# Expert FFN phase: the bias-and-relu of the hidden layer divided between VectorE and ScalarE, with separate PSUM tensors and semaphores per half

A Trainium2 kernel in raw Bass, reviewed for correctness before it was run.

## The reference

~~~python
import numpy as np
import jax
import jax.numpy as jnp
def _softmax(x, axis=-1):
    return jax.nn.softmax(x, axis=axis)
def _gelu(x):
    return jax.nn.gelu(x, approximate=True)
def _silu(x):
    return jax.nn.silu(x)
def _sigmoid(x):
    return jax.nn.sigmoid(x)
def _layernorm(x, axis=-1, eps=1e-05):
    m = jnp.mean(x, axis=axis, keepdims=True)
    v = jnp.var(x, axis=axis, keepdims=True)
    return (x - m) / jnp.sqrt(v + eps)
def _scatter_add(tgt, idx, src, axis=0):
    return tgt.at[idx].add(src)
def _segment_sum(src, seg, n):
    return jax.ops.segment_sum(src, seg, n)
kernel_name = 'mk_xattn_ffn_d1_seqx_r8_2e5a33'
def setup_inputs(seed: int=0):
    np.random.seed(seed)
    _w = jnp.asarray
    def _rec_inputs():
        import jax
        import jax.numpy as jnp
        _rk = jax.random.key(seed)
        x = 7.22e-05 + 1 * jax.random.normal(jax.random.fold_in(_rk, 1), (32, 128, 128), jnp.float32)
        _lenS = 128 - jax.random.randint(jax.random.fold_in(_rk, 7), (32,), 0, max(1, 128 // 4) + 1, jnp.int32)
        _lenS2 = 128 - jax.random.randint(jax.random.fold_in(_rk, 8), (32,), 0, max(1, 128 // 4) + 1, jnp.int32)
        _ctx_1024P = jax.random.normal(jax.random.fold_in(_rk, 11), (32, 16, 128), jnp.float32)
        _ctx_1024c = jax.random.dirichlet(jax.random.fold_in(_rk, 511), 0.3 * jnp.ones((16,), jnp.float32), (32, 128))
        _ctx_1024t = jnp.einsum('bsk,bkd->bsd', _ctx_1024c, _ctx_1024P)
        _ctx_1024t = _ctx_1024t * jax.lax.rsqrt(jnp.mean(jnp.square(_ctx_1024t)) + 1e-12) * 0.953939
        ctx_1024 = 4.13588e-05 + 0.999923 * (_ctx_1024t + 0.3 * jax.random.normal(jax.random.fold_in(_rk, 611), (32, 128, 128), jnp.float32))
        return (x, ctx_1024, _lenS2)
    x, ctx_1024, _lenS2 = _rec_inputs()
    def _L0_xattn_setup():
        import jax, jax.numpy as jnp
        import numpy as np
        import math
        NUM_HEADS = 16
        D_MODEL = 128
        BATCH = 4
        SEQ = 256
        NEG_INF = -1000000000.0
        key = jax.random.key(seed)
        ks = jax.random.split(key, 8)
        scale = 1.0 / math.sqrt(D_MODEL)
        return {'queries': jax.random.normal(ks[0], (BATCH, SEQ, D_MODEL), jnp.float32), 'keys': jax.random.normal(ks[1], (BATCH, SEQ, D_MODEL), jnp.float32), 'values': jax.random.normal(ks[2], (BATCH, SEQ, D_MODEL), jnp.float32), 'Wq': jax.random.normal(ks[3], (D_MODEL, D_MODEL), jnp.float32) * scale, 'Wk': jax.random.normal(ks[4], (D_MODEL, D_MODEL), jnp.float32) * scale, 'Wv': jax.random.normal(ks[5], (D_MODEL, D_MODEL), jnp.float32) * scale, 'Wo': jax.random.normal(ks[6], (D_MODEL, D_MODEL), jnp.float32) * scale, 'valid_lens': jax.random.randint(ks[7], (BATCH,), 1, SEQ + 1).astype(jnp.int64)}
    _L0_xattn_all = _L0_xattn_setup()
    _L0_xattn_in = {k: v for k, v in _L0_xattn_all.items() if k in ('Wq', 'Wk', 'Wv', 'Wo')}
    del _L0_xattn_all
    def _L0_ffn_setup():
        import jax, jax.numpy as jnp
        import numpy as np
        B, S, D, F, E = (1, 128, 128, 512, 8)
        EPS = 1e-05
        def _sublayer(xs, g, b, W1e, b1e, W2e, b2e):
            mu = jnp.mean(xs, axis=-1, keepdims=True)
            var = jnp.mean(jnp.square(xs - mu), axis=-1, keepdims=True)
            h = (xs - mu) * jax.lax.rsqrt(var + EPS) * g + b
            return xs + jax.nn.relu(h @ W1e.T + b1e) @ W2e.T + b2e
        key = jax.random.key(seed)
        ks = jax.random.split(key, 4)
        x = jax.random.normal(ks[0], (B, S, D), jnp.float32)
        centroids = jax.random.normal(ks[1], (E, D), jnp.float32) * 0.1
        gamma = jnp.ones((E, D), jnp.float32)
        beta = jnp.zeros((E, D), jnp.float32)
        W1 = jax.random.normal(ks[2], (E, F, D), jnp.float32) * 0.02
        b1 = jnp.zeros((E, F), jnp.float32)
        W2 = jax.random.normal(ks[3], (E, D, F), jnp.float32) * 0.02
        b2 = jnp.zeros((E, D), jnp.float32)
        return {'x': x, 'centroids': centroids, 'gamma': gamma, 'beta': beta, 'W1': W1, 'b1': b1, 'W2': W2, 'b2': b2}
    _L0_ffn_all = _L0_ffn_setup()
    _L0_ffn_in = {k: v for k, v in _L0_ffn_all.items() if k in ('centroids', 'gamma', 'beta', 'W1', 'b1', 'W2', 'b2')}
    del _L0_ffn_all
    return {'x': x, 'ctx_1024': ctx_1024, '_lenS2': _lenS2, 'L0_xattn_Wq': _L0_xattn_in['Wq'], 'L0_xattn_Wk': _L0_xattn_in['Wk'], 'L0_xattn_Wv': _L0_xattn_in['Wv'], 'L0_xattn_Wo': _L0_xattn_in['Wo'], 'L0_ffn_centroids': _L0_ffn_in['centroids'], 'L0_ffn_gamma': _L0_ffn_in['gamma'], 'L0_ffn_beta': _L0_ffn_in['beta'], 'L0_ffn_W1': _L0_ffn_in['W1'], 'L0_ffn_b1': _L0_ffn_in['b1'], 'L0_ffn_W2': _L0_ffn_in['W2'], 'L0_ffn_b2': _L0_ffn_in['b2']}
def reference(x, ctx_1024, _lenS2, L0_xattn_Wq, L0_xattn_Wk, L0_xattn_Wv, L0_xattn_Wo, L0_ffn_centroids, L0_ffn_gamma, L0_ffn_beta, L0_ffn_W1, L0_ffn_b1, L0_ffn_W2, L0_ffn_b2):
    import jax
    import jax.numpy as jnp
    def _L0_xattn_ref(queries, keys, values, Wq, Wk, Wv, Wo, valid_lens):
        import jax, jax.numpy as jnp
        import numpy as np
        import math
        NUM_HEADS = 16
        D_MODEL = 128
        BATCH = 4
        SEQ = 256
        NEG_INF = -1000000000.0
        B, S, D = queries.shape
        H = NUM_HEADS
        dh = D // H
        def split_heads(x, W):
            y = jnp.einsum('bsd,od->bso', x, W)
            return y.reshape(B, S, H, dh).transpose(0, 2, 1, 3)
        q = split_heads(queries, Wq)
        k = split_heads(keys, Wk)
        v = split_heads(values, Wv)
        scores = jnp.einsum('bhqd,bhkd->bhqk', q, k) / math.sqrt(dh)
        mask = jnp.arange(S)[None, None, None, :] >= valid_lens[:, None, None, None]
        scores = jnp.where(mask, NEG_INF, scores)
        attn = jax.nn.softmax(scores, axis=-1)
        out = jnp.einsum('bhqk,bhkd->bhqd', attn, v)
        out = out.transpose(0, 2, 1, 3).reshape(B, S, D)
        return jnp.einsum('bsd,od->bso', out, Wo)
    def _L0_ffn_ref(x, centroids, gamma, beta, W1, b1, W2, b2):
        import jax, jax.numpy as jnp
        import numpy as np
        B, S, D, F, E = (1, 128, 128, 512, 8)
        EPS = 1e-05
        def _sublayer(xs, g, b, W1e, b1e, W2e, b2e):
            mu = jnp.mean(xs, axis=-1, keepdims=True)
            var = jnp.mean(jnp.square(xs - mu), axis=-1, keepdims=True)
            h = (xs - mu) * jax.lax.rsqrt(var + EPS) * g + b
            return xs + jax.nn.relu(h @ W1e.T + b1e) @ W2e.T + b2e
        feats = x.reshape(-1, x.shape[-1])
        scores = jax.lax.stop_gradient(feats @ centroids.T)
        expert = jnp.argmax(scores, axis=1)
        onehot = jax.nn.one_hot(expert, E, dtype=feats.dtype)
        alpha = jax.nn.sigmoid(jnp.sum(feats * centroids[expert], axis=-1, keepdims=True))
        ys = jax.vmap(_sublayer, in_axes=(None, 0, 0, 0, 0, 0, 0))(feats, gamma, beta, W1, b1, W2, b2)
        y = jnp.einsum('te,etd->td', onehot, ys)
        out = alpha * y + (1.0 - alpha) * feats
        return out.reshape(x.shape)
    x = x + _L0_xattn_ref(_layernorm(x, axis=-1), ctx_1024, ctx_1024, L0_xattn_Wq, L0_xattn_Wk, L0_xattn_Wv, L0_xattn_Wo, _lenS2)
    x = x + _L0_ffn_ref(_layernorm(x, axis=-1), L0_ffn_centroids, L0_ffn_gamma, L0_ffn_beta, L0_ffn_W1, L0_ffn_b1, L0_ffn_W2, L0_ffn_b2)
    return x
_drawn_inputs = setup_inputs
def setup_inputs(seed=0):
    import zlib
    import numpy as np
    out = dict(_drawn_inputs(seed))
    spreads = {'L0_ffn_gamma': (1.0, 0.6),
     'L0_ffn_beta': (0.0, 2.0),
     'L0_ffn_b1': (0.0, 0.668),
     'L0_ffn_b2': (0.0, 0.1)}
    factors = {}
    for name, (base, spread) in spreads.items():
        noise = np.random.default_rng([zlib.crc32(name.encode()), seed]).standard_normal(out[name].shape)
        drawn = base * np.exp(spread * noise) if base else spread * noise
        out[name] = jnp.asarray(drawn.astype(out[name].dtype))
    for name, factor in factors.items():
        out[name] = (out[name] * factor).astype(out[name].dtype)
    return out
~~~

## The kernel before

This version passed the check below.

Parts that the change does not touch are left out, as marked.

~~~python
import struct
from contextlib import ExitStack
import concourse.bass as bass
from concourse import mybir
F32 = mybir.dt.float32
BF16 = mybir.dt.bfloat16
I32 = mybir.dt.int32
ALU = mybir.AluOpType
ACT = mybir.ActivationFunctionType
AX = mybir.AxisListType
def xattn_ffn_kernel(nc, x_dram, ctx_dram, lens_dram, wq_dram, wk_dram, wv_dram, wo_dram,
                     cent_dram, gamma_dram, beta_dram, w1_dram, b1_dram, w2_dram, b2_dram, out_dram):
    B, S, D = x_dram.shape
    P = 128
    H, DH = 16, D // 16
    CB = 4
    NCH = B // CB
    TOK = CB * S
    SG = 4
    SLOTS = CB * (H // SG)
    NPAIR = H // 2
    NT = 6
    HROWS = NT * DH
    SROWS = 2 * HROWS
    MROWS = SROWS + 3
    VW = 32
    QSCALE = float(DH) ** -0.5
    EPS = 1e-5
    ONE_ONE = struct.unpack("<f", struct.pack("<I", 0x3F803F80))[0]
    E, F, _ = w1_dram.shape
    FC = F // P
    T = B * S
    UN = 8
    NTILE = -(-(T // P + E - 1) // UN) * UN
    PW = 2 * D + 4
    GATE, TOKEN = 2 * D, 2 * D + 1
    NOWHERE = 1 << 20
    XT, QQ, CT, KK, VV, FT = 0, 2, 3, 5, 7, 12
    E_FIRST = 2
    PREPARE = (1, 3, 6, 8, 11, 13)
    NPL = 7
    POS = SLOTS
    STEPS = NCH + 4
    assert S == P and D == P and DH == 8
    es = ExitStack()
    with es:
        def sb(name, shape, dt=F32):
            return es.enter_context(nc.sbuf_tensor(name, shape, dt))
        def psum(name, shape, dt=F32):
            return es.enter_context(nc.psum_tensor(name, shape, dt))
        def sem(name):
            return es.enter_context(nc.semaphore(name))
        q_scr = nc.dram_tensor("q_scr", (P, NT, TOK), BF16, kind="Internal").ap()
        k_scr = nc.dram_tensor("k_scr", (P, NT, TOK), BF16, kind="Internal").ap()
        m_scr = nc.dram_tensor("m_scr", (96, S), BF16, kind="Internal").ap()
        routed = nc.dram_tensor("routed", (E * T + P, PW), F32, kind="Internal").ap()
        x_all = sb("x_all", [P, B, D])
        ctx_in = sb("ctx_in", [P, CB, D])
        ctx_first = sb("ctx_first", [P, CB, D])
        mask_chunk = sb("mask_chunk", [P, CB], I32)
        xn = sb("xn", [P, CB, D])
        xnT = sb("xnT", [P, TOK])
        ctxT = [sb(f"ctxT{i}", [P, TOK]) for i in range(2)]
        q_parts = sb("q_parts", [P, 3, TOK], BF16)
        k_parts = sb("k_parts", [P, 3, TOK], BF16)
# ... lines 66 to 97 left out
        keep = sb("keep", [P, B])
        w1_stage = [sb(f"w1_stage{i}", [P, FC, D]) for i in range(4)]
        w2_stage = [sb(f"w2_stage{i}", [P, F]) for i in range(4)]
        w1_rawT = [sb(f"w1_rawT{i}", [P, F]) for i in range(2)]
        w1T = sb("w1T", [P, E, F])
        w2T = sb("w2T", [P, E, FC * D])
        b1_in = sb("b1_in", [E * FC, P])
        b1T = sb("b1T", [P, E * FC])
        b2_row = sb("b2_row", [P, E, D])
        gammaT = sb("gammaT", [P, E])
# ... lines 108 to 150 left out
        tile_row = sb("tile_row", [P, NTILE], I32)
        tile_expert = sb("tile_expert", [P, NTILE], I32)
        empty = sb("empty", [P, PW])
        stack_mem = q_stack[0][:, :, :, :].rearrange("p s i t -> p (s i t)").bitcast(F32)
        tile_in = [stack_mem[:, 512 * i:512 * i + PW] for i in range(UN)]
        zT = [oT_raw[:, 0, P * i:P * (i + 1)] for i in range(4)]
        w1_now = w1_rawT
        hidT = w2_stage
        y_sum = [oT_raw[:, 1, D * i:D * (i + 1)] for i in range(2)]
        y_out = [xn[:, i] for i in range(4)]
        s_bank = psum("s_bank", [P, 2, SG, S])
        st_bank = psum("st_bank", [P, 2, SG, S])
        pv_bank = psum("pv_bank", [P, 2, 4 * S])
        pj_bank = psum("pj_bank", [P, TOK])
        misc = psum("misc", [P, 512])
        mT_ps = misc[0:96, 384:384 + S // 2].bitcast(BF16)
        score_ps = misc[:, 448:448 + CB * E]
        rank_ps = misc[:, 480:480 + CB * E]
        names = ("weights_in ident_done x_in x_first lens_in ctx_in_s wt_done wt_copied const_done mask_done "
                 "stats_done ln_step ln_pow rstd_ready vare_ready ln_done xn_ready ctx_ready mchunk pj_done xT_ready ctxT_ready "
                 "q_hi k_hi q_rest_r k_rest_r q_mid k_mid q_lo k_lo keep_cols v_done v_ready scr_written "
                 "stack_in s_done max_done m_hi m_rest1 m_mid m_rest2 mp_ready mt_done mT_ready m_written m_in "
                 "st_done exp_done pv_done otraw_ready oq_done zinv_ready on_ready onT_done onT_ready "
                 "wo_done x1_done out_done0 out_done1 out_done2 out_done3 stack_init0 stack_init1 ones_init v_init pool_turn sp_turn "
                 "vec_in b2_in w_in0 w_in1 w_in2 w_in3 w1t_done w2t_done w1raw_ready w2T_ready beta_done w1T_ready b1_ready "
                 "route_init stat_step stats_ready route_vars pl_step feats_ready z_ready residual_ready best_ready choice_step here_ready before_ready rank_read fT_done fT_ready score_done "
                 "gate_exp place_step place_ready onehot_ready rank_done row_ready score_read vec_turn moments_read token_next scattered vec_turned vecT_ready "
                 "count_done table_step pad_ready padded table_ready tile_in0 tile_in1 tile_in2 tile_in3 tile_in4 tile_in5 tile_in6 tile_in7 empty_in "
                 "zt_done zT_ready up_done w1_here hidT_ready down_done ysum_ready y_ready").split()
        s = {n: sem(n) for n in names}
        block = es.enter_context(nc.Block())
        CREDIT = 2
        PV_CREDIT = 4
        def load_expert(engine, e):
            engine.dma_start(w1_stage[e % 4][:, :, :], w1_dram[e].rearrange("(c f) d -> f c d", f=P)).then_inc(s[f"w_in{e % 4}"], 16)
            engine.dma_start(w2_stage[e % 4][:, :], w2_dram[e]).then_inc(s[f"w_in{e % 4}"], 16)
        @block.sync
        def _(sp):
            sp.dma_start(x_all[:, 0:CB, :], x_dram[0:CB].rearrange("b t d -> t b d")).then_inc(s["x_first"], 16)
            sp.dma_start(lens_i[:, :], lens_dram.rearrange("(o b) -> o b", o=1).broadcast_to([P, B])).then_inc(s["lens_in"], 16)
            sp.dma_start(x_all[:, CB:2 * CB, :], x_dram[CB:2 * CB].rearrange("b t d -> t b d")).then_inc(s["x_first"], 16)
            for i, w in enumerate((wq_dram, wk_dram, wv_dram, wo_dram)):
                sp.dma_start(w_raw[:, i, :], w).then_inc(s["weights_in"], 16)
            def load_ctx(c):
                src = ctx_dram[bass.ds(CB * c, CB)]
                sp.dma_start(ctx_in[:, :, :], src.rearrange("b t d -> t b d")).then_inc(s["ctx_in_s"], 16)
                sp.dma_start(ctx_first[:, :, :], src[:, 0:1, :].rearrange("b o d -> o b d").broadcast_to([P, CB, D])).then_inc(s["ctx_in_s"], 16)
            load_ctx(0)
            with nc.allow_non_contiguous_dma(reason="8 x 128 values"):
                sp.dma_start(gammaT[:, :], gamma_dram.rearrange("e d -> d e")).then_inc(s["vec_in"], 16)
                sp.dma_start(betaT[:, :], beta_dram.rearrange("e d -> d e")).then_inc(s["vec_in"], 16)
            sp.dma_start(cent[:, :], cent_dram).then_inc(s["vec_in"], 16)
            sp.dma_start(b1_in[:, :], b1_dram.rearrange("e (c f) -> (e c) f", f=P)).then_inc(s["vec_in"], 16)
# ... lines 204 to 213 left out
            def step(t, r):
                k = 2 * t + r
                known = isinstance(t, int)
                if not known or 1 <= k <= NCH:
                    if not known or k >= 3:
# ... lines 219 to 258 left out
            def load_tile(t, q):
                i = UN * t + q
                if not (isinstance(t, int) and t == 0):
                    sp.wait_ge(s["y_ready"], i - UN + 1)
                    sp.sem_inc(s["sp_turn"])
                    sp.wait_ge(s[f"out_done{q % 4}"], 16 * (2 * t + q // 4 - 1))
                    sp.sem_inc(s["sp_turn"])
                row = sp.value_load(tile_row[0:1, bass.ds(i, 1)], min_val=0, max_val=E * T)
                sp.dma_start(tile_in[q], routed[bass.ds(row, P), :]).then_inc(s[f"tile_in{q}"], 16)
            for q in range(UN):
                load_tile(0, q)
# ... lines 270 to 275 left out
        def _(pool):
# ... lines 277 to 281 left out
            pool.iota(key_id[:, :], pattern=[[0, 1]], base=0, channel_multiplier=1,
                      allow_small_or_imprecise_dtypes=True).then_inc(s["const_done"], 1)
            for m in (ident, ident16):
                pool.memset(m[:, :], 0.0).then_inc(s["ident_done"], 1)
# ... lines 286 to 294 left out
            def constants():
# ... lines 296 to 314 left out
                pool.iota(token_f[:, :], pattern=[[S, CB]], base=0, channel_multiplier=1,
                          allow_small_or_imprecise_dtypes=True).then_inc(s["route_init"], 1)
                pool.wait_ge(s["route_init"], 3)
                pool.dma_start(routed[E * T:E * T + P, :], empty[:, :]).then_inc(s["scattered"], 16)
# ... lines 319 to 331 left out
            def residual(c, buf):
                if not (isinstance(c, int) and c == 0):
                    pool.wait_ge(s["scattered"], 16 + 16 * CB * (c - 1))
                pool.wait_ge(s["feats_ready"], c + 1)
                pool.tensor_tensor(rows[buf][:, :, D:2 * D], feats[:, :, :], x_all[:, bass.ds(CB * c, CB), :], ALU.add).then_inc(s["residual_ready"], 1)
            def scatter(c, buf):
                pool.wait_ge(s["residual_ready"], c + 1)
# ... lines 339 to 347 left out
            def keep_columns(c, buf):
# ... lines 349 to 353 left out
                pool.tensor_copy(v_blk[buf][:, :, :, DH:2 * DH],
                                 keep[:, bass.ds(CB * c, CB)].unsqueeze(2).unsqueeze(3).broadcast_to([P, CB, H, DH])).then_inc(s["keep_cols"], 1)
            def step(t, r):
                k = 2 * t + r
# ... lines 358 to 383 left out
            def store(t, q):
                pool.wait_ge(s["y_ready"], UN * t + q + 1)
                pool.sem_inc(s["pool_turn"])
                pool.indirect_dma_start(out=out_rows, out_offset=bass.IndirectOffsetOnAxis(ap=tile_in[q][:, TOKEN:TOKEN + 1].bitcast(I32), axis=0),
# ... lines 388 to 392 left out
        def _(act):
# ... lines 394 to 397 left out
            def expert_weights(e):
                r = e % 2
                act.wait_ge(s["w1t_done"], e + 1)
                if e >= 2:
                    act.wait_ge(s["beta_done"], e - 1)
                    act.wait_ge(s["w1T_ready"], e - 1)
                act.activation(w1_rawT[r][:, :], st_bank[:, r].rearrange("p a b -> p (a b)"), ACT.Copy).then_inc(s["w1raw_ready"], 1)
                act.wait_ge(s["w2t_done"], e + 1)
                act.activation(w2T[:, e, :], pv_bank[:, r, :], ACT.Copy).then_inc(s["w2T_ready"], 1)
                if e + 4 < E:
                    load_expert(act, e + 4)
            def normalise(c):
                act.wait_ge(s["ln_done"], (1 if isinstance(c, int) and c < 2 else 2))
                for b in range(CB):
                    last = act.activation(xn[:, b, :], x_all[:, bass.ds(CB * c + b, 1), :].rearrange("p o d -> p (o d)"), ACT.Identity,
# ... lines 413 to 421 left out
            def max_out(c, half):
                act.wait_ge(s["mt_done"], 2 * c + half + 1)
                if not (isinstance(c, int) and c == 0 and half == 0):
                    act.wait_ge(s["m_in"], 16 * (2 * c + half))
                act.activation(mT[:, :], mT_ps, ACT.Copy).then_inc(s["mT_ready"], 1)
# ... lines 427 to 432 left out
            def step(t, r):
                k = 2 * t + r
                known = isinstance(t, int)
                proj, vals, sc = (not known or a <= k < a + NCH for a in (0, 1, 1))
                st, tail, pick = (not known or a <= k < a + NCH for a in (2, 3, 4))
                more = not known or k < NCH - 1
                for pos in range(POS):
                    if st:
                        act.wait_ge(s["st_done"], SLOTS * (k - 2) + pos + 1)
                        act.wait_ge(s["pv_done"], SLOTS * (k - 2) + pos + 1)
                        act.activation(e_ring[:, pos % 4], st_bank[:, pos % 2], ACT.Exp).then_inc(s["exp_done"], 1)
                    if proj and pos == XT:
                        act.wait_ge(s["pj_done"], 4 * k + 1)
# ... lines 446 to 454 left out
                    if vals and pos == VV:
# ... lines 456 to 460 left out
                        for b in range(CB):
                            act.activation(v_blk[(r + 1) % 2][:, b, :, 0:DH], pj_bank[:, S * b:S * (b + 1)].rearrange("p (h d) -> p h d", h=H),
                                           ACT.Copy, scale=keep[:, bass.ds(CB * (k - 1) + b, 1)]).then_inc(s["v_ready"], 1)
                    if proj and pos == CT:
                        act.wait_ge(s["pj_done"], 4 * k + 3)
# ... lines 466 to 491 left out
                    if tail and pos == 11:
# ... lines 493 to 495 left out
                        for b in range(CB):
                            last = act.activation(rows[(r + 1) % 2][:, b, 0:D], x_all[:, bass.ds(CB * (k - 3) + b, 1), :].rearrange("p o d -> p (o d)"),
                                                  ACT.Identity, bias=f_bias[:, b:b + 1], scale=f_rz[:, b:b + 1])
                        last.then_inc(s["z_ready"], 1)
                    if tail and pos == FT:
# ... lines 501 to 503 left out
                        act.wait_ge(s["pj_done"], 4 * k + 1)
                        normalise(k + 1)
                    if known and k == 1 and pos in PREPARE:
                        expert_weights(PREPARE.index(pos) + E_FIRST)
            normalise(0)
            step(0, 0)
            act.wait_ge(s["vec_turned"], 1)
            act.activation(centT[:, :], pj_bank[:, 0:E], ACT.Copy)
            act.activation(b1T[:, :], pj_bank[:, 64:64 + E * FC], ACT.Copy).then_inc(s["vecT_ready"], 1)
            for e in range(E_FIRST):
                expert_weights(e)
            for k in range(1, 4):
                if k == 3:
                    act.wait_ge(s["route_init"], 3)
                step(k // 2, k % 2)
            with act.Fori(2, NCH // 2 - 1) as t:
                step(t, 0)
                step(t, 1)
            for k in range(NCH - 2, STEPS):
                step(k // 2, k % 2)
            def fetch_w1(t, q):
                i = UN * t + q
                e = act.value_load(tile_expert[0:1, bass.ds(i, 1)], min_val=0, max_val=E - 1)
                if not (isinstance(t, int) and i < 2):
                    act.wait_ge(s["up_done"], i - 1)
                act.activation(w1_now[q % 2][:, :], w1T[:, bass.ds(e, 1), :].rearrange("p o n -> p (o n)"), ACT.Copy).then_inc(s["w1_here"], 1)
            def turned_z(t, q):
                i = UN * t + q
                act.wait_ge(s["zt_done"], i + 1)
                if not (isinstance(t, int) and i < 4):
                    act.wait_ge(s["up_done"], i - 3)
                act.activation(zT[q % 4], (misc, pj_bank)[q % 2][:, 0:P], ACT.Copy).then_inc(s["zT_ready"], 1)
            act.wait_ge(s["table_ready"], 1)
            turned_z(0, 0)
            fetch_w1(0, 0)
            turned_z(0, 1)
            def tiles_of(t, last):
                for q in range(UN):
                    if not (last and q == UN - 1):
                        fetch_w1(t if q < UN - 1 else t + 1, (q + 1) % UN)
                    if not (last and q >= UN - 2):
                        turned_z(t if q < UN - 2 else t + 1, (q + 2) % UN)
            tiles_of(0, False)
            with act.Fori(1, NTILE // UN - 1) as t:
                tiles_of(t, False)
            tiles_of(NTILE // UN - 1, True)
        @block.vector
        def _(dve):
            dve.sem_inc(s["max_done"], CREDIT)
            dve.sem_inc(s["x1_done"], 1)
            def ones_rows(i):
                dve.memset(k_stack[i][SROWS:MROWS, :, :].rearrange("p s t -> p (s t)").bitcast(F32), ONE_ONE).then_inc(s["ones_init"], 1)
            ones_rows(0)
            dve.wait_ge(s["lens_in"], 16)
            dve.wait_ge(s["const_done"], 1)
            dve.tensor_copy(lens_f[:, :], lens_i[:, :]).then_inc(s["mchunk"], 1)
            dve.wait_ge(s["mchunk"], 1)
            dve.tensor_scalar(nonempty[:, :], lens_f[:, :], 0.0, None, ALU.is_gt).then_inc(s["mchunk"], 1)
            dve.tensor_scalar(masked_f[:, :], lens_f[:, :], key_id[:, 0:1], None, ALU.is_le).then_inc(s["mchunk"], 1)
            dve.wait_ge(s["mchunk"], 3)
            dve.tensor_tensor(tmp_a[:, :], masked_f[:, :], nonempty[:, :], ALU.mult).then_inc(s["mchunk"], 1)
            dve.wait_ge(s["mchunk"], 4)
            dve.tensor_copy(masked_i[:, :], tmp_a[:, :]).then_inc(s["mchunk"], 1)
            dve.tensor_scalar(keep[:, :], tmp_a[:, :], -1.0, 1.0, ALU.mult, ALU.add).then_inc(s["mask_done"], 1)
            def x_stats(i, lo, hi):
# ... lines 569 to 574 left out
                else:
                    dve.wait_ge(s["x_in"], 16 * (NCH // 2 - 1))
                    with dve.Fori(lo // CB, hi // CB) as c:
                        for b in range(CB):
                            last = dve.bn_stats(stats[:, bass.ds(CB * c + b, 1), :], x_all[:, bass.ds(CB * c + b, 1), :])
                        last.then_inc(s["stats_done"], 1)
                    dve.wait_ge(s["stats_done"], 1 + (hi - lo) // CB)
# ... lines 582 to 599 left out
            def mask_ctx(c):
                dve.tensor_copy(mask_chunk[:, :], masked_i[:, bass.ds(CB * c, CB)]).then_inc(s["mchunk"], 1)
                dve.wait_ge(s["mchunk"], 6 + c)
                dve.wait_ge(s["ctx_in_s"], 32 * (c + 1))
# ... lines 604 to 621 left out
            def expert_weights(e):
# ... lines 623 to 625 left out
                dve.wait_ge(s["beta_done"], e + 1)
                br = b1T[:, FC * e:FC * (e + 1)]
                dve.tensor_tensor(br, st_bank[:, r, 0, 0:FC], br, ALU.add).then_inc(s["b1_ready"], 1)
            def row_stats(c):
                dve.wait_ge(s["x1_done"], 1 + CB * (c + 1))
                for b in range(CB):
                    last = dve.bn_stats(f_stats[:, b, :], x_all[:, bass.ds(CB * c + b, 1), :])
                last.then_inc(s["stat_step"], 1)
                if not (isinstance(c, int) and c == 0):
                    dve.wait_ge(s["pl_step"], NPL * c)
                dve.wait_ge(s["stat_step"], c + 1)
# ... lines 637 to 708 left out
            def add_to_x(c, b):
                dve.wait_ge(s["wo_done"], CB * c + b + 1)
                xr = x_all[:, bass.ds(CB * c + b, 1), :].rearrange("p o d -> p (o d)")
                dve.tensor_tensor(xr, misc[:, S:2 * S], xr, ALU.add).then_inc(s["x1_done"], 1)
            def step(t, r):
                k = 2 * t + r
                known = isinstance(t, int)
                proj, sc = (not known or a <= k < a + NCH for a in (0, 1))
                st, tail, pick = (not known or a <= k < a + NCH for a in (2, 3, 4))
                more = not known or k < NCH - 1
                for pos in range(POS):
# ... lines 720 to 738 left out
                    if sc:
                        dve.wait_ge(s["s_done"], SLOTS * (k - 1) + pos + 1)
                        if pos % 8 == 0 and not (known and k == 1 and pos == 0):
                            dve.wait_ge(s["mp_ready"], 2 * (k - 1) + pos // 8)
                        dve.tensor_reduce(neg_max[:, (pos // 4) % 2, SG * (pos % 4):SG * (pos % 4 + 1)], s_bank[:, pos % 2], AX.X, ALU.max,
                                          negate=True).then_inc(s["max_done"], 1)
                    if tail and pos == 14:
                        choose(k - 3, 0)
# ... lines 747 to 783 left out
            dve.wait_ge(s["count_done"], 1)
            link(dve.tensor_copy(count[:, :], pj_bank[:, 0:E]))
            link(dve.tensor_scalar(c_tmp[:, :], count[:, :], key_id[:, 0:1], None, ALU.add))
            link(dve.tensor_scalar(c_over[:, :], c_tmp[:, :], float(T), float(NOWHERE), ALU.is_ge, ALU.mult))
            link(dve.tensor_tensor(c_tmp[:, :], c_tmp[:, :], expert_base[:, :], ALU.add))
            dve.tensor_tensor(pad_place[:, :], c_tmp[:, :], c_over[:, :], ALU.add).then_inc(s["pad_ready"], 1)
            link(dve.tensor_tensor(has_tile[:, :, :], count[:, :].unsqueeze(2).broadcast_to([P, E, T // P]),
                                   tile_bound[:, :].unsqueeze(1).broadcast_to([P, E, T // P]), ALU.is_gt))
            link(dve.tensor_reduce(tiles[:, :], has_tile[:, :, :], AX.X, ALU.add))
            link(dve.tensor_tensor_scan(tiles_to[:, :], ones_e[:, :], tiles[:, :], 0.0, ALU.mult, ALU.add))
            wide = [P, NTILE, E]
            link(dve.tensor_tensor(passed[:, :, :], tile_id[:, :].unsqueeze(2).broadcast_to(wide), tiles_to[:, :].unsqueeze(1).broadcast_to(wide), ALU.is_ge))
            link(dve.tensor_reduce(tile_e[:, :, 0], passed[:, :, :], AX.X, ALU.add))
            link(dve.tensor_tensor(passed[:, :, :], passed[:, :, :], tiles[:, :].unsqueeze(1).broadcast_to(wide), ALU.mult))
            link(dve.tensor_reduce(tile_b[:, :, 0], passed[:, :, :], AX.X, ALU.add))
            link(dve.scalar_tensor_tensor(out=tile_b[:, :, 0], in0=tile_e[:, :, 0], scalar=float(T // P), in1=tile_b[:, :, 0], op0=ALU.mult, op1=ALU.subtract))
            link(dve.tensor_tensor(tile_b[:, :, 0], tile_b[:, :, 0], tile_id[:, :], ALU.add))
            dve.tensor_scalar(tile_expert[:, :], tile_e[:, :, 0], float(E - 1), None, ALU.min)
            dve.tensor_scalar(tile_row[:, :], tile_b[:, :, 0], float(P), float(E * T), ALU.mult, ALU.min).then_inc(s["table_ready"], 1)
            dve.wait_ge(s["table_ready"], 1)
            dve.wait_ge(s["b2_in"], 16)
            def hidden(t, q):
                i = UN * t + q
                e = dve.value_load(tile_expert[0:1, bass.ds(i, 1)], min_val=0, max_val=E - 1)
                dve.wait_ge(s["up_done"], i + 1)
                if not (isinstance(t, int) and i < 2):
                    dve.wait_ge(s["down_done"], i - 1)
                for c in range(FC):
                    last = dve.tensor_scalar(hidT[q % 2][:, P * c:P * (c + 1)], s_bank[:, q % 2, c, :],
                                             b1T[:, bass.ds(FC * e + c, 1)], 0.0, ALU.add, ALU.max)
                last.then_inc(s["hidT_ready"], 1)
            def finish(t, q):
                i = UN * t + q
                e = dve.value_load(tile_expert[0:1, bass.ds(i, 1)], min_val=0, max_val=E - 1)
                dve.wait_ge(s["down_done"], i + 1)
                dve.tensor_tensor(y_sum[q % 2], pv_bank[:, q % 2, 0:D], b2_row[:, bass.ds(e, 1), :].rearrange("p o n -> p (o n)"),
                                  ALU.add).then_inc(s["ysum_ready"], 1)
                if not (isinstance(t, int) and i < 4):
                    dve.wait_ge(s[f"out_done{q % 4}"], 16 * (2 * t + q // 4))
                dve.wait_ge(s["ysum_ready"], i + 1)
                dve.scalar_tensor_tensor(out=y_out[q % 4], in0=y_sum[q % 2], scalar=tile_in[q][:, GATE:GATE + 1],
                                         in1=tile_in[q][:, D:2 * D], op0=ALU.mult, op1=ALU.add).then_inc(s["y_ready"], 1)
            def tiles_of(t, first):
                for q in range(UN):
                    hidden(t, q)
                    if not (first and q == 0):
                        finish(t if q else t - 1, (q - 1) % UN)
            tiles_of(0, True)
            with dve.Fori(1, NTILE // UN) as t:
                tiles_of(t, False)
            finish(NTILE // UN - 1, UN - 1)
        @block.tensor
        def _(pe):
            pe.sem_inc(s["pv_done"], PV_CREDIT)
            pe.sem_inc(s["oq_done"], CREDIT)
# ... lines 839 to 845 left out
            def expert_weights(e):
                r = e % 2
                pe.wait_ge(s[f"w_in{e % 4}"], 32 * (e // 4 + 1))
                if e >= 2:
                    pe.wait_ge(s["b1_ready"], e - 1)
                    pe.wait_ge(s["w2T_ready"], e - 1)
                for c in range(FC):
                    last = pe.transpose(st_bank[:, r, c, :], w1_stage[e % 4][:, c, :], ident[:, :])
                last.then_inc(s["w1t_done"], 1)
                for c in range(FC):
                    last = pe.transpose(pv_bank[:, r, P * c:P * (c + 1)], w2_stage[e % 4][:, P * c:P * (c + 1)], ident[:, :])
                last.then_inc(s["w2t_done"], 1)
            def beta_part(e):
                pe.wait_ge(s["w1raw_ready"], e + 1)
                for c in range(FC):
                    last = pe.matmul(st_bank[:, e % 2, 0, c:c + 1], w1_rawT[e % 2][:, P * c:P * (c + 1)], betaT[:, e:e + 1], start=True, stop=True)
                last.then_inc(s["beta_done"], 1)
            def queries_first(c, b):
# ... lines 864 to 872 left out
            def through_wo(c, b):
                pe.wait_ge(s["onT_ready"], CB * c + b + 1)
                pe.matmul(misc[:, S:2 * S], oT_norm[:, :], wT[:, 3, :], start=True, stop=True).then_inc(s["wo_done"], 1)
            def turn_max(c, half):
                pe.wait_ge(s["mp_ready"], 2 * c + half + 1)
                if not (isinstance(c, int) and c == 0 and half == 0):
                    pe.wait_ge(s["mT_ready"], 2 * c + half)
                pe.transpose(mT_ps, m_parts[:, :, :, :].rearrange("q p h b -> q (p h b)"), ident16[:, :]).then_inc(s["mt_done"], 1)
            def weighed(c, b, g, buf):
# ... lines 882 to 888 left out
                for j in range(SG):
                    last = pe.matmul(pv_bank[32 * j:32 * (j + 1), b % 2, S * g:S * (g + 1)], v_blk[buf][:, b, SG * g + j, :],
                                     e_ring[:, n % 4, j, :], start=True, stop=True)
                last.then_inc(s["pv_done"], 1)
            def step(t, r):
                k = 2 * t + r
                known = isinstance(t, int)
                proj, vals, sc = (not known or a <= k < a + NCH for a in (0, 1, 1))
                st, tail, pick = (not known or a <= k < a + NCH for a in (2, 3, 4))
                for pos in range(POS):
# ... lines 899 to 901 left out
                    if st:
# ... lines 903 to 905 left out
                        for j in range(2):
                            last = pe.matmul(st_bank[:, pos % 2, 2 * j:2 * j + 2, :], k_stack[r][0:MROWS, 2 * g + j, S * b:S * (b + 1)],
                                             q_stack[r][0:MROWS, 2 * g + j, :, S * b:S * (b + 1)], start=True, stop=True)
                        last.then_inc(s["st_done"], 1)
                    if sc:
# ... lines 911 to 913 left out
                        for j in range(4):
                            pr = 2 * g + j // 2
                            last = pe.matmul(s_bank[:, pos % 2, j, :], q_stack[(r + 1) % 2][0:SROWS, pr, j % 2, S * b:S * (b + 1)],
                                             k_stack[(r + 1) % 2][0:SROWS, pr, S * b:S * (b + 1)], start=True, stop=True)
                        last.then_inc(s["s_done"], 1)
                    if st and pos >= 2:
# ... lines 920 to 933 left out
                    if proj and pos == QQ:
                        pe.wait_ge(s["xT_ready"], k + 1)
                        pe.matmul(pj_bank[:, :], wT[:, 0, :], xnT[:, :], start=True, stop=True).then_inc(s["pj_done"], 1)
                    if vals and pos == VV:
                        if proj:
# ... lines 939 to 941 left out
                        for b in range(CB):
                            last = pe.matmul(pj_bank[:, S * b:S * (b + 1)], ctxT[(r + 1) % 2][:, S * b:S * (b + 1)], wT[:, 2, :], start=True, stop=True)
                        last.then_inc(s["v_done"], 1)
                    if proj and pos == CT:
# ... lines 946 to 950 left out
                    if proj and pos == KK:
                        pe.wait_ge(s["ctxT_ready"], k + 1)
                        pe.matmul(pj_bank[:, :], wT[:, 1, :], ctxT[r][:, :], start=True, stop=True).then_inc(s["pj_done"], 1)
                    if tail and pos == FT:
                        pe.wait_ge(s["feats_ready"], k - 2)
# ... lines 956 to 990 left out
                    if tail and pos == 14:
                        pe.wait_ge(s["fT_ready"], k - 2)
                        pe.wait_ge(s["x1_done"], 1 + (CB * (k - 2) + 2 if st else CB * (k - 2)))
                        for b in range(CB):
                            last = pe.matmul(score_ps[:, E * b:E * (b + 1)], featsT[:, S * b:S * (b + 1)], centT[:, :], start=True, stop=True)
                        last.then_inc(s["score_done"], 1)
                    if known and k == 1 and pos in PREPARE:
# ... lines 998 to 1000 left out
                    if pick and pos == 6:
# ... lines 1002 to 1004 left out
                        pe.wait_ge(s["before_ready"], k - 4) if not (known and k == 4) else None
                        pe.matmul(rank_ps, upto[:, :], onehot[:, :, :].rearrange("p b e -> p (b e)"), start=True, stop=False)
                        pe.matmul(rank_ps, ones16[:, :], before[:, :].unsqueeze(1).broadcast_to([P, CB, E]), start=False, stop=False)
                        for b in range(CB - 1):
# ... lines 1009 to 1014 left out
            pe.transpose(pj_bank[:, 0:E], cent[:, :], ident[0:E, 0:E])
            pe.transpose(pj_bank[:, 64:64 + E * FC], b1_in[:, :], ident[0:E * FC, 0:E * FC]).then_inc(s["vec_turned"], 1)
            for e in range(E_FIRST):
                expert_weights(e)
                beta_part(e)
            step(0, 1)
            pe.wait_ge(s["w2T_ready"], E)
            pe.wait_ge(s["b1_ready"], E)
            step(1, 0)
            pe.wait_ge(s["route_init"], 3)
            step(1, 1)
            with pe.Fori(2, NCH // 2) as t:
                step(t, 0)
                step(t, 1)
            for k in range(NCH, STEPS):
                step(k // 2, k % 2)
            pe.wait_ge(s["before_ready"], NCH)
            pe.matmul(pj_bank[:, 0:E], ones16[:, :], before[:, :], start=True, stop=True).then_inc(s["count_done"], 1)
            def turn_z(t, q):
                pe.wait_ge(s[f"tile_in{q}"], 16 * (t + 1))
                pe.transpose((misc, pj_bank)[q % 2][:, 0:P], tile_in[q][:, 0:D], ident[:, :]).then_inc(s["zt_done"], 1)
            def up(t, q):
                i = UN * t + q
                pe.wait_ge(s["zT_ready"], i + 1)
                pe.wait_ge(s["w1_here"], i + 1)
                if not (isinstance(t, int) and i < 2):
                    pe.wait_ge(s["hidT_ready"], i - 1)
                for c in range(FC):
                    last = pe.matmul(s_bank[:, q % 2, c, :], w1_now[q % 2][:, P * c:P * (c + 1)], zT[q % 4], start=True, stop=True)
                last.then_inc(s["up_done"], 1)
            def down(t, q):
                i = UN * t + q
                e = pe.value_load(tile_expert[0:1, bass.ds(i, 1)], min_val=0, max_val=E - 1)
                pe.wait_ge(s["hidT_ready"], i + 1)
                if not (isinstance(t, int) and i < 2):
                    pe.wait_ge(s["ysum_ready"], i - 1)
                for c in range(FC):
                    last = pe.matmul(pv_bank[:, q % 2, 0:D], hidT[q % 2][:, P * c:P * (c + 1)],
                                     w2T[:, bass.ds(e, 1), D * c:D * (c + 1)].rearrange("p o n -> p (o n)"), start=(c == 0), stop=(c == FC - 1))
                last.then_inc(s["down_done"], 1)
            def tiles_of(t, first, last):
                for q in range(UN):
                    up(t, q)
                    if not (first and q == 0):
                        down(t if q else t - 1, (q - 1) % UN)
                    if not (last and q >= UN - 2):
                        turn_z(t if q < UN - 2 else t + 1, (q + 2) % UN)
            pe.wait_ge(s["table_ready"], 1)
            turn_z(0, 0)
            turn_z(0, 1)
            tiles_of(0, True, False)
            with pe.Fori(1, NTILE // UN - 1) as t:
                tiles_of(t, False, False)
            tiles_of(NTILE // UN - 1, False, True)
            down(NTILE // UN - 1, UN - 1)
_INS = ['x', 'ctx_1024', '_lenS2', 'L0_xattn_Wq', 'L0_xattn_Wk', 'L0_xattn_Wv', 'L0_xattn_Wo', 'L0_ffn_centroids',
        'L0_ffn_gamma', 'L0_ffn_beta', 'L0_ffn_W1', 'L0_ffn_b1', 'L0_ffn_W2', 'L0_ffn_b2']
_OUT = (32, 128, 128)
def kernel(**inputs):
# ... lines 1074 to 1079 left out
    for name in _INS:
        a = _np.ascontiguousarray(inputs[name])
        arrays[f"in_{name}_dram"] = a
        args.append(nc.dram_tensor(f"in_{name}_dram", a.shape, _mybir.dt.from_np(a.dtype), kind="ExternalInput").ap())
    out = nc.dram_tensor("out_dram", _OUT, F32, kind="ExternalOutput").ap()
# ... lines 1085 to 1088 left out
~~~

## The change

In the routed expert phase, VectorE alone added the bias and applied relu to all four 128-column chunks of each tile. The change gives chunks 0 and 1 to VectorE, read from `s_bank`, and chunks 2 and 3 to ScalarE, read from `st_bank`, which is idle once attention is over. `up_done` and `hidT_ready` each become a pair, so each half moves at its own pace, and `down` waits for both halves. The aim is to shorten the VectorE work per tile and overlap the two evacuations.

~~~diff
--- before.py
+++ after.py
@@ -37,8 +37,9 @@
     NOWHERE = 1 << 20
     XT, QQ, CT, KK, VV, FT = 0, 2, 3, 5, 7, 12
     E_FIRST = 2
     PREPARE = (1, 3, 6, 8, 11, 13)
+    SIDES = (range(FC // 2), range(FC // 2, FC))
     NPL = 7
     POS = SLOTS
     STEPS = NCH + 4
     assert S == P and D == P and DH == 8
@@ -175,9 +176,9 @@
                  "vec_in b2_in w_in0 w_in1 w_in2 w_in3 w1t_done w2t_done w1raw_ready w2T_ready beta_done w1T_ready b1_ready "
                  "route_init stat_step stats_ready route_vars pl_step feats_ready z_ready residual_ready best_ready choice_step here_ready before_ready rank_read fT_done fT_ready score_done "
                  "gate_exp place_step place_ready onehot_ready rank_done row_ready score_read vec_turn moments_read token_next scattered vec_turned vecT_ready "
                  "count_done table_step pad_ready padded table_ready tile_in0 tile_in1 tile_in2 tile_in3 tile_in4 tile_in5 tile_in6 tile_in7 empty_in "
-                 "zt_done zT_ready up_done w1_here hidT_ready down_done ysum_ready y_ready").split()
+                 "zt_done zT_ready up_done0 up_done1 w1_here hidT_ready0 hidT_ready1 down_done ysum_ready y_ready").split()
         s = {n: sem(n) for n in names}
         block = es.enter_context(nc.Block())
         CREDIT = 2
         PV_CREDIT = 4
@@ -524,22 +525,33 @@
             def fetch_w1(t, q):
                 i = UN * t + q
                 e = act.value_load(tile_expert[0:1, bass.ds(i, 1)], min_val=0, max_val=E - 1)
                 if not (isinstance(t, int) and i < 2):
-                    act.wait_ge(s["up_done"], i - 1)
+                    act.wait_ge(s["up_done1"], i - 1)
                 act.activation(w1_now[q % 2][:, :], w1T[:, bass.ds(e, 1), :].rearrange("p o n -> p (o n)"), ACT.Copy).then_inc(s["w1_here"], 1)
             def turned_z(t, q):
                 i = UN * t + q
                 act.wait_ge(s["zt_done"], i + 1)
                 if not (isinstance(t, int) and i < 4):
-                    act.wait_ge(s["up_done"], i - 3)
+                    act.wait_ge(s["up_done1"], i - 3)
                 act.activation(zT[q % 4], (misc, pj_bank)[q % 2][:, 0:P], ACT.Copy).then_inc(s["zT_ready"], 1)
+            def hidden(t, q, e):
+                i = UN * t + q
+                act.wait_ge(s["up_done1"], i + 1)
+                if not (isinstance(t, int) and i < 2):
+                    act.wait_ge(s["down_done"], i - 1)
+                for c in SIDES[1]:
+                    last = act.activation(hidT[q % 2][:, P * c:P * (c + 1)], st_bank[:, q % 2, c, :], ACT.Relu,
+                                          bias=b1T[:, bass.ds(FC * e + c, 1)])
+                last.then_inc(s["hidT_ready1"], 1)
             act.wait_ge(s["table_ready"], 1)
             turned_z(0, 0)
             fetch_w1(0, 0)
             turned_z(0, 1)
             def tiles_of(t, last):
                 for q in range(UN):
+                    e = act.value_load(tile_expert[0:1, bass.ds(UN * t + q, 1)], min_val=0, max_val=E - 1)
+                    hidden(t, q, e)
                     if not (last and q == UN - 1):
                         fetch_w1(t if q < UN - 1 else t + 1, (q + 1) % UN)
                     if not (last and q >= UN - 2):
                         turned_z(t if q < UN - 2 else t + 1, (q + 2) % UN)
@@ -804,15 +816,15 @@
             dve.wait_ge(s["b2_in"], 16)
             def hidden(t, q):
                 i = UN * t + q
                 e = dve.value_load(tile_expert[0:1, bass.ds(i, 1)], min_val=0, max_val=E - 1)
-                dve.wait_ge(s["up_done"], i + 1)
+                dve.wait_ge(s["up_done0"], i + 1)
                 if not (isinstance(t, int) and i < 2):
                     dve.wait_ge(s["down_done"], i - 1)
-                for c in range(FC):
+                for c in SIDES[0]:
                     last = dve.tensor_scalar(hidT[q % 2][:, P * c:P * (c + 1)], s_bank[:, q % 2, c, :],
                                              b1T[:, bass.ds(FC * e + c, 1)], 0.0, ALU.add, ALU.max)
-                last.then_inc(s["hidT_ready"], 1)
+                last.then_inc(s["hidT_ready0"], 1)
             def finish(t, q):
                 i = UN * t + q
                 e = dve.value_load(tile_expert[0:1, bass.ds(i, 1)], min_val=0, max_val=E - 1)
                 dve.wait_ge(s["down_done"], i + 1)
@@ -1036,17 +1048,19 @@
             def up(t, q):
                 i = UN * t + q
                 pe.wait_ge(s["zT_ready"], i + 1)
                 pe.wait_ge(s["w1_here"], i + 1)
-                if not (isinstance(t, int) and i < 2):
-                    pe.wait_ge(s["hidT_ready"], i - 1)
-                for c in range(FC):
-                    last = pe.matmul(s_bank[:, q % 2, c, :], w1_now[q % 2][:, P * c:P * (c + 1)], zT[q % 4], start=True, stop=True)
-                last.then_inc(s["up_done"], 1)
+                for side in range(2):
+                    if not (isinstance(t, int) and i < 2):
+                        pe.wait_ge(s[f"hidT_ready{side}"], i - 1)
+                    for c in SIDES[side]:
+                        last = pe.matmul((s_bank, st_bank)[side][:, q % 2, c, :], w1_now[q % 2][:, P * c:P * (c + 1)], zT[q % 4], start=True, stop=True)
+                    last.then_inc(s[f"up_done{side}"], 1)
             def down(t, q):
                 i = UN * t + q
                 e = pe.value_load(tile_expert[0:1, bass.ds(i, 1)], min_val=0, max_val=E - 1)
-                pe.wait_ge(s["hidT_ready"], i + 1)
+                pe.wait_ge(s["hidT_ready0"], i + 1)
+                pe.wait_ge(s["hidT_ready1"], i + 1)
                 if not (isinstance(t, int) and i < 2):
                     pe.wait_ge(s["ysum_ready"], i - 1)
                 for c in range(FC):
                     last = pe.matmul(pv_bank[:, q % 2, 0:D], hidT[q % 2][:, P * c:P * (c + 1)],
~~~

## The check

The check is the build for the chip, then a run in the instruction-level simulator with its race detector on. The run must end, and the outputs must be finite and agree with the reference within bounds. The ways it can end:

A. it passes
B. a data race: two accesses to the same memory (SBUF, PSUM or DRAM) that nothing orders, a PSUM bank conflict among them
C. a semaphore race: a wait that different increments can meet, or an increment or clear that is not ordered with a wait and can change what the wait sees
D. deadlock or hang: instructions wait on each other for ever, whether the build finds the cycle, the simulator stops, or the run times out
E. NaN or inf turns up in an output or on the way
F. wrong values: finite, but they differ from the reference by more than the check allows
G. a read of memory that was never written or still holds another tile's data, or an access out of bounds
H. the build refuses the kernel: no space, an operand or instruction that the hardware rules do not allow, or a check of the builder such as low-precision accumulation
I. the chip stops the program with an error

## The review, before the run

Constants: `F`=512, so `FC`=4 and `SIDES` is {0,1} and {2,3}. `NTILE`=40 and `UN`=8, giving five groups of eight tiles.

**`st_bank`, the newly reused PSUM.** Its earlier users are the w1 transposes, ScalarE's copies into `w1_rawT`, `beta_part`, the attention scores, ScalarE's `Exp` and VectorE's `b1T` addition.
- The first `up` waits on `w1_here` >= 1. `fetch_w1(0, 0)` raises it after every `Exp` in ScalarE's program.
- TensorE has also waited for `b1_ready` >= E and for `table_ready`, which covers VectorE's reads.
- PSUM space does not change: 2+2+2+1+1 = 8 banks.

**Bank conflicts.** Each `[:, q % 2]` slice of `s_bank` or `st_bank` is one 2 KiB bank.
- In this phase only VectorE reads `s_bank` and only ScalarE reads `st_bank`. The Trainium skill's PSUM page makes two engines on one bank and quadrant an error even when both read, so using separate tensors matters.
- TensorE rewrites the bank of tile i-2 only after `pe.wait_ge(s[f"hidT_ready{side}"], i - 1)`. Readers start at `up_done0` or `up_done1` >= i+1.

**`hidT` (`w2_stage`).** VectorE writes columns 0:256 and ScalarE writes 256:512.
- `down` waits for both `hidT_ready0` and `hidT_ready1` >= i+1.
- Both writers wait for `down_done` >= i-1 before reusing a slot.
- For tiles 0 and 1, the old contents were read by the w2 transposes. ScalarE passed `w2t_done` >= e+1 for every expert, so its new writes come after those reads. The staging DMAs come before the transposes through `w_in`.

**`w1_now` and `zT`.** Both reuse waits now use `up_done1`. Side 1 is issued after side 0 and matmuls complete in program order, so that increment covers both sides' reads. `fetch_w1` waits i-1 for two slots and `turned_z` waits i-3 for four.

**`b1T` and `tile_expert`.** ScalarE now reads `b1T`, last written by VectorE in `expert_weights`. `act.wait_ge(s["table_ready"], 1)` follows those writes in VectorE's order. `tile_expert` was already read by ScalarE behind the same wait.

**Deadlock, the place to trace hardest.** ScalarE is now a consumer of `up` as well as its supplier. Its order is `hidden(i)`, `fetch_w1(i+1)`, `turned_z(i+2)`. TensorE's order is `up(i)`, `down(i-1)`, `turn_z(i+2)`.
- `up(0)` needs `w1_here`=1 and `zT_ready`=1, both raised before `hidden(0)`.
- `up(1)` needs `w1_here`=2, raised after `hidden(0)`, which needs only `up(0)`.
- `turned_z(3)` needs `zt_done`=4, so it needs `down(0)`, which needs both halves of `hidden(0)`. Both are already reachable.
- In general, `hidden(i)` needs `up(i)` and `down(i-2)`. `up(i)` needs `fetch_w1(i)`, `turned_z(i)` and `hidden(i-2)`, all earlier in ScalarE's program. `down(i-2)` precedes `up(i)` on TensorE.
- VectorE's `finish(i-1)` needs `down(i-1)`, which does not depend on it. No cycle appears.

**Counts.** `up_done0`, `up_done1`, `hidT_ready0` and `hidT_ready1` each reach 40, and each has one incrementing engine. ScalarE covers groups 0, 1..3 and 4. The last group drops only prefetches that do not exist. Counting the name list gives 133 semaphores, up from 131.

**Builder rules.** The doubtful operand is `bias=b1T[:, bass.ds(FC * e + c, 1)]`, a register-offset bias. The code already uses a register-offset `scale=keep[:, bass.ds(...)]` on ScalarE and pointer biases such as `f_bias`. ScalarE's value loads double in the loop body to 16, the same as VectorE's. A leftover use of the old semaphore names in an unshown line would fail, but the visible users are all converted.

**Numerics.** `Relu(in + bias)` equals add-then-max in fp32. The skill's ScalarE page lists relu among the fillers present in every table set. Each chunk is one complete matmul with `start=True, stop=True`, so clearing the bank's written bits loses no sum.

The place that deserves least trust is the dynamic bias operand together with ScalarE's extra registers. Ordering is closed by the waits quoted above.

A 90%, B 3%, C 1%, D 2%, E 0.5%, F 1%, G 0.5%, H 1.5%, I 0.5%

Forecast: A

## The result

The version passed the check.

## Why

The pass shows that the build accepted the new operands, no race was reported, and the outputs agreed. The explanation below comes from the code; no version with a wait removed was run.

**Bank ownership.** In the expert phase TensorE writes chunks 0 and 1 into `s_bank[:, q % 2]` and chunks 2 and 3 into `st_bank[:, q % 2]`. Each slice is one 2 KiB bank. VectorE reads only the first and ScalarE only the second, so the two never share a bank there. Keeping all four chunks in `s_bank` would have put both readers on one bank and quadrant, which the Trainium skill's PSUM page counts as a collision, even for two reads, when they overlap in time (not run).

**Rewriting a bank.** `pe.wait_ge(s[f"hidT_ready{side}"], i - 1)` guards the rewrite of tile i-2's bank. TensorE's order gives the same guarantee earlier: `down(i-2)` stands before `up(i)` and waits for both `hidT_ready0` and `hidT_ready1` to reach i-1.

**The hidden tile.** VectorE writes columns 0:256 of `hidT[q % 2]` and ScalarE 256:512. `down` reads all four chunks, so it needs both new waits. Tile 39, the last of `NTILE` = 40, shows this most clearly. `down(39)` follows `up(39)`, whose latest need in ScalarE's program is `fetch_w1(39)`, and ScalarE issues that after `hidden(38)` and before `hidden(39)`. Only `pe.wait_ge(s["hidT_ready1"], i + 1)` orders ScalarE's `hidden(39)` before that read, so without it the read would race (not run). Reuse of a slot is covered by `down_done` >= i-1 on both writers.

**Reuse of `w1_now` and `zT`.** ScalarE's `hidden(i)` waits for `up_done1` >= i+1 and stands before `fetch_w1(i+1)` and `turned_z(i+2)`. Those two ask for only i and i-1, so their own waits are already met. Side 1 is issued after side 0, so `up_done1` covers both sides' reads, given that matmuls complete in issue order.

**No cycle.** ScalarE runs `hidden(i)`, `fetch_w1(i+1)`, `turned_z(i+2)`. TensorE runs `up(i)`, `down(i-1)`, `turn_z(i+2)`. `hidden(i)` needs `up(i)` and `down(i-2)`, and `down(i-2)` stands before `up(i)` on TensorE. `up(i)` needs ScalarE work that stands before `hidden(i)`.

A small reordering would close a cycle. Suppose ScalarE ran `hidden` one tile late, after the prefetch: `turned_z(3)` would then stand before `hidden(0)` on ScalarE, while `down(0)` stands before `turn_z(3)` on TensorE. `turned_z(3)` would wait for `turn_z(3)`, and `down(0)` for `hidden(0)` (not run).

**First use of the new places.** `up(0)` waits for `w1_here`, which ScalarE raises after all its `Exp` reads of `st_bank`. TensorE also waited for `b1_ready` >= E, which covers VectorE's printed reads there. ScalarE reads `b1T` only after `table_ready`, which VectorE raises after its additions into it.

**Numbers.** `ACT.Relu` with `bias=b1T[...]` computes the same add and clamp as `ALU.add, ALU.max`. Chunks 2 and 3 are single matmuls with `start=True, stop=True`, so no partial sum is at stake.

**Not settled.** The pass does not show which overlapping waits could be dropped. Nothing shown measures speed. `fetch_w1(i+1)` now stands behind `hidden(i)` and so behind `up(i)`, where before the latest `up` it stood behind was `up(i-1)`.

## On a chip

No chip run is shown. The simulator pass leaves the gain or loss in time open, as well as whether the register-offset bias and the parallel reads of `s_bank` and `st_bank` behave the same on silicon. By the skill's PSUM page, different banks run clean, and by its ScalarE page, relu is in every table set, so on bank sharing and the function table neither page gives a reason to expect a difference; they do not treat the register-offset bias.

## The review in hindsight

The forecast was right. Two steps decided it: showing that each bank of `s_bank` and `st_bank` has one reading engine in this phase, and placing ScalarE's order `hidden(i)`, `fetch_w1(i+1)`, `turned_z(i+2)` beside TensorE's `up(i)`, `down(i-1)`, `turn_z(i+2)`. The second matters most, because ScalarE became both supplier and consumer of `up`.

The operand it trusted least, `bias=b1T[:, bass.ds(FC * e + c, 1)]`, was accepted by the build. Its comparison with the existing `scale=keep[:, bass.ds(...)]` was a sound reason to expect that.

Two small gaps remain. It said TensorE rewrites a bank "only after" the `hidT_ready{side}` wait in `up`, and treated the `up_done1` waits in `fetch_w1` and `turned_z` as the guards. It did not notice that `down(i-2)` and `hidden(i)` already imply them. In the deadlock trace it said `finish(i-1)` needs `down(i-1)`, but did not follow the return edge: `down(i)` waits for `ysum_ready` >= i-1, that is `finish(i-2)`. That edge points to earlier work on VectorE, so the conclusion stands.

## What to carry to other kernels

When one engine's work on a PSUM result is divided between two engines, give each its own bank and its own completion semaphore, and check that the consumer of the joined result waits for both. If the new worker also supplies the producer, write both program orders side by side and test each wait against them, since moving one call can close a cycle. Check the last tile on its own, because there the prefetch chain that orders earlier tiles by accident has ended.
